# A change to a kernel

A Trainium2 kernel in raw Bass. Each change is traced through the code before it is run; then its result is given, and at the end why.

## The inputs

The reference program's inputs, by name, type and shape:

~~~text
L0_attn_x: float32 [8, 512, 128]
L0_ffn_weight: float32 [128, 128]
L1_attn_w_qkv: float32 [3072, 128]
L1_attn_w_out: float32 [128, 1024]
L1_attn_b_out: float32 [128]
L1_attn_ln_g: float32 [64]
L1_attn_ln_b: float32 [64]
L1_attn_w1: float32 [16, 64]
L1_attn_b1: float32 [16]
L1_attn_w2: float32 [1, 16]
L1_attn_b2: float32 [1]
L1_ffn_attn_norm_w: float32 [128]
L1_ffn_ffn_norm_w: float32 [128]
L1_ffn_wq: float32 [128, 128]
L1_ffn_wk: float32 [32, 128]
L1_ffn_wv: float32 [32, 128]
L1_ffn_wo: float32 [128, 128]
L1_ffn_gate_w: float32 [8, 128]
L1_ffn_expert_w: float32 [8, 128, 128]
~~~

## The kernel

This version passes the check below. Parts that the changes do not touch are left out, as marked.

~~~python
import concourse.bass as bass
from concourse import mybir
from contextlib import ExitStack
FP32 = mybir.dt.float32
BF16 = mybir.dt.bfloat16
ALU = mybir.AluOpType
ACT = mybir.ActivationFunctionType
AX = mybir.AxisListType
B, S, D = 8, 512, 128
R = 4
SEG = 64
TILES = B * R
CT = 8
CHUNKS = TILES // CT
DH, HEADS = 64, 16
# ... lines 16 to 18 left out
LOWEST = -3e38
HD4, KV4, NE = 8, 4, 8
# ... lines 21 to 23 left out
SLOTS = 6
EARLY = 2
# ... lines 26 to 28 left out
RMS_EPS = 1e-6
LN_EPS = 1e-5
# ... lines 31 to 33 left out
class Phase:
    def __init__(self, nc, ctx, tag=""):
        self.nc, self.ctx, self.tag, self.all_sems = nc, ctx, tag, []
    def sb(self, name, shape, dt=FP32):
        return self.ctx.enter_context(self.nc.sbuf_tensor(self.tag + name, shape, dt))
    def ps(self, name, shape, dt=FP32):
        return self.ctx.enter_context(self.nc.psum_tensor(self.tag + name, shape, dt))
    def sem(self, name):
# ... lines 42 to 46 left out
    def sems(self, names):
        return {n: self.sem(n) for n in names.split()}
def dilated_and_ternary_phase(nc, top, dram):
    with ExitStack() as ctx:
        ph = Phase(nc, ctx, "a_")
        sm = ph.sems(
            "loaded_first loaded zeroed ones eps ident_bf "
            "tern_abs tern_scale tern_steps tern_low tern_full part1 rest1 part2 parts parts_psum parts_out "
            "mean_w mean_w_out centred_psum centred "
            "s1_stats s1_mv s1_std s1_rstd s1_norm s1_n s1_nT_psum s1_nT s1_scores s1_E s1_sum s1_sq s1_O s1_ostats s1_omv "
            "s1_var s1_ostd s1_orstd s1_x s1_shift "
# ... lines 58 to 61 left out
        chunks = range(CHUNKS)
# ... lines 63 to 65 left out
        X = [top.X[:, tiles[c], :] for c in chunks]
# ... lines 67 to 79 left out
        mv = {s: small(f"mv_{s}", 2) for s in st}
# ... lines 81 to 92 left out
        scale = ph.sb("scale", [128, 1])
# ... lines 94 to 98 left out
        done = [c + 1 for c in chunks]
# ... lines 100 to 106 left out
        with nc.Block() as block:
# ... lines 108 to 113 left out
            def _(dve):
# ... lines 115 to 272 left out
                def norm3(c):
                    dve.wait_ge(sm["s3_std"], done[c])
                    nc.vector.reciprocal(rs3[c][:, :], std3[c][:, :]).then_inc(sm["s3_rstd"], 1)
# ... lines 276 to 282 left out
                def qnorm(c):
                    dve.wait_ge(sm["s3_qstd"], done[c])
                    nc.vector.reciprocal(qrs[c][:, :], qstd[c][:, :]).then_inc(sm["s3_qrstd"], 1)
# ... lines 286 to 289 left out
                def score(c):
# ... lines 291 to 295 left out
                    nc.vector.tensor_reduce(dots[c], weighed[c], AX.X, ALU.add).then_inc(sm["s3_sum"], 1)
# ... lines 297 to 312 left out
            def _(act):
                def root(out, src, ready, s, c, bias):
                    act.wait_ge(sm[ready], done[c])
                    nc.scalar.activation(out[c][:, :], src, ACT.Sqrt, bias=bias).then_inc(sm[s], 1)
                def by_channel(s, c):
                    act.wait_ge(sm[s + "T_psum"], done[c])
                    nc.scalar.activation(nT[c][:, :, :], PS[c][:, :, :], ACT.Copy).then_inc(sm[s + "T"], 1)
                def std_1(c):
                    root(std1, mv["s1_"][c][:, :, 1], "s1_mv", "s1_std", c, top.eps[:, :])
                def normalise1(c):
                    act.wait_ge(sm["s1_norm"], done[c])
                    for t in range(CT):
                        last = nc.scalar.activation(n[c][:, t, :], X[c][:, t, :], ACT.Identity,
                                                    bias=nb1[c][:, t:t + 1], scale=rs1[c][:, t:t + 1])
# ... lines 327 to 329 left out
                def exponential(c):
                    act.wait_ge(sm["zeroed"], done[c])
                    act.wait_ge(sm["s1_scores"], done[c])
                    for a in range(2):
                        seg = slice(SEG * a, SEG * a + SEG)
                        last = nc.scalar.activation(expS[c][seg, :, seg], PS[c][seg, :, seg], ACT.Exp,
                                                    scale=float(D) ** -0.5)
# ... lines 337 to 351 left out
                def normalise3(c):
                    act.wait_ge(sm["s3_qnorm"], done[c])
                    for t in range(CT):
                        last = nc.scalar.activation(z[c][:, t, :], PS[c][:, t, 0:DH], ACT.Identity,
                                                    bias=qnb[c][:, t:t + 1], scale=qrs[c][:, t:t + 1])
# ... lines 357 to 368 left out
                for c in chunks:
                    act.dma_start(X[c][:, :, :], dram["x"][:, tiles[c], :]).then_inc(x_in[c], 16)
                act.wait_ge(sm["eps"], 1)
# ... lines 372 to 382 left out
            def _(pool):
# ... lines 384 to 387 left out
                def normalise3(c):
                    pool.wait_ge(sm["s3_rstd"], done[c])
                    pool.wait_ge(sm["s1_O"], done[c])
                    pool.wait_ge(sm["ones"], 1 + CHUNKS)
# ... lines 392 to 396 left out
                nc.gpsimd.memset(top.eps[:, :], LN_EPS).then_inc(sm["eps"], 1)
# ... lines 398 to 403 left out
            def _(pe):
# ... lines 405 to 408 left out
                def mm(out, lhsT, rhs, start=True, stop=True):
                    return nc.tensor.matmul(out, lhsT, rhs, start=start, stop=stop)
# ... lines 411 to 446 left out
                def turned_weights():
# ... lines 448 to 451 left out
                    mm(centred, top.centre[:, :], top.w_qmeanT[:, :]).then_inc(sm["centred_psum"], 1)
# ... lines 453 to 472 left out
                def gate(c):
                    pe.wait_ge(sm["s3_H"], done[c])
                    pe.wait_ge(sm["ones"], done[c] + 1)
                    for t in range(CT):
                        last = mm(PS[c][:, 0, PROJ * t:PROJ * t + PROJ], HT[c][:, D * t:D * t + D], top.w1T[:, :])
                    last.then_inc(sm["s3_pre"], 1)
# ... lines 479 to 487 left out
def gated_attention_phase(nc, top, dram):
    with ExitStack() as ctx:
        ph = Phase(nc, ctx, "b_")
        sm = ph.sems(
# ... lines 492 to 504 left out
        gate = ph.sb("gate", [128, R, B])
# ... lines 506 to 521 left out
        PT = [top.O4[:, HEADS * Q:HEADS * Q + HEADS, :] for Q in range(NQ)]
# ... lines 523 to 525 left out
        HALF = HEADS // 4
        place = lambda h: h % 2 * (HEADS // 2) + h // 2
        bcast = lambda a, n: a.rearrange("p (t o) -> p t o", o=1).broadcast_to([128, a.shape[1], n])
        with nc.Block() as block:
# ... lines 530 to 535 left out
            def _(dve):
# ... lines 537 to 556 left out
                nc.vector.tensor_scalar(gden[:, :, :], egate[:, :, :], 1.0, None, ALU.add).then_inc(sm["gate_den"], 1)
                dve.wait_ge(sm["gate_den"], 1)
                nc.vector.reciprocal(gate[:, :, :], gden[:, :, :]).then_inc(sm["gate"], 1)
# ... lines 560 to 576 left out
                dve.wait_ge(sm["gate"], 1)
# ... lines 578 to 608 left out
                nc.vector.tensor_tensor(yu[:, :], ya[:, :], top.b_out[:, :], ALU.add).then_inc(sm["yu"], 1)
# ... lines 610 to 617 left out
                for Q in range(NQ):
                    dve.wait_ge(sm["diag_d"], Q + 1)
                    dve.wait_ge(sm["diag_a"], Q + 1)
                    nc.vector.tensor_reduce(dmax[Q][:, :], diag[Q][:, :, :], AX.X, ALU.max).then_inc(sm["dmax"], 1)
# ... lines 622 to 626 left out
                for Q in range(NQ):
                    dve.wait_ge(sm["probs"], Q + 1)
                    nc.vector.tensor_reduce(dsum[Q][:, :], diag[Q][:, :, :], AX.X, ALU.add).then_inc(sm["dsum"], 1)
# ... lines 630 to 634 left out
                    nc.vector.reciprocal(dsum[Q][:, :], dsum[Q][:, :]).then_inc(sm["rden"], 1)
# ... lines 636 to 654 left out
            def _(act):
                nc.scalar.activation(egate[:, :, :], top.score[:, :].rearrange("p (b r) -> p r b", r=R), ACT.Exp,
                                     scale=-1.0).then_inc(sm["exp_gate"], 1)
# ... lines 658 to 673 left out
            def _(pe):
                def mm(out, lhsT, rhs, start=True, stop=True):
                    return nc.tensor.matmul(out, lhsT, rhs, start=start, stop=stop)
# ... lines 677 to 738 left out
                for Q in range(NQ):
# ... lines 740 to 744 left out
                    for h in range(HEADS):
                        rows = slice(DH * (h % 2), DH * (h % 2) + DH)
                        at = place(h)
# ... lines 748 to 760 left out
                for Q in range(NQ):
# ... lines 762 to 766 left out
                    mm(y[:, D:2 * D], top.batch_rows[:, Q, :], yu[:, :]).then_inc(sm["Y_psum"], 1)
        ph.close()
def load_stack(sp, top, dram, b, u):
    c = b % 2
    sp.wait_ge(top.stored[b], 96)
    for a in range(2):
        at = slice(64 * a, 64 * a + SLOTS * HD4)
# ... lines 774 to 777 left out
def projection_phase(nc, top, dram):
    with ExitStack() as ctx:
        ph = Phase(nc, ctx, "c_")
        sm = ph.sems("rms_bias y_psum y_stats y_mv y_std y_rstd x y_shift shift x_stats x_mv std rstd norm a n4 aT_psum aT "
                     "q_psum k_psum v_psum q1 k1 qr kr q2 k2 q3 k3 v_ready zeroed ones")
        batches = range(B)
        two, three = range(2), range(3)
# ... lines 785 to 792 left out
        std, rs = small("std", 2, R), small("rs", 2, R)
        rms_bias = ph.sb("rms_bias", [128, 1])
        PY = [ph.ps(f"PY{c}", [128, R, D]) for c in two]
        PT = [ph.ps(f"PT{c}", [128, S]) for c in two]
        PQ = [ph.ps(f"PQ{c}", [128, S]) for c in two]
        PK = [ph.ps(f"PK{c}", [128, S]) for c in two]
        X, N4 = top.X, top.N4
        TURNS = range(-1, B + 3)
        def wait(eng, sem, value):
            if value > 0:
                eng.wait_ge(sem, value)
        with nc.Block() as block:
            @block.sync
            def _(sp):
                for n in batches:
                    c = n % 3
                    for slot, times, qpart, kpart in PAIRS:
                        sp.wait_ge(sm["q3"], n + 1)
                        sp.wait_ge(sm["k3"], n + 1)
                        sp.dma_start(dram["q_store"](n, slot, times), Qp[c][:, qpart:qpart + times, :])\
                            .then_inc(top.stored[n], 16)
                        sp.dma_start(dram["k_store"](n, slot, times),
                                     Kp[c][:, kpart:kpart + 1, :].broadcast_to([KVD, times, S]))\
                            .then_inc(top.stored[n], 16)
                    if n in (1, 2):
                        sp.wait_ge(sm["ones"], 2)
# ... lines 819 to 821 left out
            def _(pool):
                def normed(n):
                    pool.wait_ge(sm["norm"], n + 1)
# ... lines 825 to 835 left out
                nc.gpsimd.memset(rms_bias[:, :], RMS_EPS * LN_EPS).then_inc(sm["rms_bias"], 1)
# ... lines 837 to 847 left out
            def _(dve):
                def stats(src, st, mv, n, s):
                    for t in range(R):
                        last = nc.vector.bn_stats(st[n][:, t, :], src(t))
                    last.then_inc(sm[s + "stats"], 1)
                    dve.wait_ge(sm[s + "stats"], n + 1)
                    for t in range(R):
                        last = nc.vector.bn_aggr(mv[n][:, t, :], st[n][:, t, :])
                    last.then_inc(sm[s + "mv"], 1)
                def attended(n):
                    dve.wait_ge(sm["y_std"], n + 1)
                    nc.vector.reciprocal(y_rs[n][:, :], y_std[n][:, :]).then_inc(sm["y_rstd"], 1)
# ... lines 860 to 865 left out
                def shifts(n):
# ... lines 867 to 871 left out
                    nc.vector.tensor_tensor(top.shift[:, R * n:R * n + R], top.shift[:, R * n:R * n + R], y_sh[n][:, :],
                                            ALU.add).then_inc(sm["shift"], 1)
                def norm_scalars(n):
                    dve.wait_ge(sm["std"], n + 1)
                    nc.vector.reciprocal(rs[n][:, :, :], std[n][:, :, :]).then_inc(sm["rstd"], 1)
                    dve.wait_ge(sm["rstd"], n + 1)
                    dve.wait_ge(sm["x_mv"], n + 1)
                    nc.vector.scalar_tensor_tensor(out=nb[n][:, :], in0=x_mv[n][:, :, 0], scalar=-1.0,
                                                   in1=rs[n][:, 1, :], op0=ALU.mult, op1=ALU.mult)\
                        .then_inc(sm["norm"], 1)
# ... lines 882 to 909 left out
            def _(act):
                def normalise(n):
                    act.wait_ge(sm["norm"], n + 1)
                    wait(act, sm["aT_psum"], n - 1)
                    for t in range(R):
                        last = nc.scalar.activation(a[n % 2][:, t, :], X[:, R * n + t, :], ACT.Identity,
                                                    bias=nb[n][:, t:t + 1], scale=rs[n][:, 1, t:t + 1])
# ... lines 917 to 921 left out
                def deviations_x(n):
                    act.wait_ge(sm["x_mv"], n + 1)
                    nc.scalar.activation(std[n][:, 0, :], x_mv[n][:, :, 1], ACT.Sqrt, bias=top.eps[:, :])
                    nc.scalar.activation(std[n][:, 1, :], x_mv[n][:, :, 1], ACT.Sqrt, scale=1.0 + RMS_EPS,
                                         bias=rms_bias[:, :]).then_inc(sm["std"], 1)
                def by_channel(n):
                    act.wait_ge(sm["aT_psum"], n + 1)
                    wait(act, sm["v_psum"], n - 1)
                    nc.scalar.activation(aT[n % 2][:, :], PT[n % 2][:, :], ACT.Copy).then_inc(sm["aT"], 1)
                def first_parts(n):
                    if n >= 3:
                        act.wait_ge(top.stored[n - 3], 96)
                    for part, ps, s0, s1 in ((Kp, PK[n % 2][0:KVD, :], "k_psum", "k1"),
                                             (Qp, PQ[n % 2][:, :], "q_psum", "q1")):
                        act.wait_ge(sm[s0], n + 1)
                        nc.scalar.activation(part[n % 3][:, 0, :], ps, ACT.Copy).then_inc(sm[s1], 1)
                def second_parts(n):
                    for part, rest, sr, s2 in ((Kp, Kr, "kr", "k2"), (Qp, Qr, "qr", "q2")):
                        act.wait_ge(sm[sr], n + 1)
                        nc.scalar.activation(part[n % 3][:, 1, :], rest[n % 2][:, :], ACT.Copy).then_inc(sm[s2], 1)
# ... lines 942 to 956 left out
            def _(pe):
                def mm(out, lhsT, rhs, start=True, stop=True):
                    return nc.tensor.matmul(out, lhsT, rhs, start=start, stop=stop)
# ... lines 960 to 970 left out
                def by_channel(n):
                    pe.wait_ge(sm["a"], n + 1)
                    wait(pe, sm["v_ready"], n - 1)
                    at = PT[n % 2][:, :].rearrange("c (p r) -> c r p", r=R)
# ... lines 975 to 977 left out
                def project(n):
                    pe.wait_ge(sm["aT"], n + 1)
                    wait(pe, sm["kr"], n - 1)
                    mm(PK[n % 2][0:KVD, :], top.wk4T[:, :], aT[n % 2][:, :]).then_inc(sm["k_psum"], 1)
                    wait(pe, sm["qr"], n - 1)
                    mm(PQ[n % 2][:, :], top.wq4T[:, :], aT[n % 2][:, :]).then_inc(sm["q_psum"], 1)
                    for t in range(R):
                        last = mm(PT[n % 2][:, KVD * t:KVD * t + KVD], aT[n % 2][:, 128 * t:128 * t + 128],
                                  top.wv4T[:, :])
                    last.then_inc(sm["v_psum"], 1)
# ... lines 988 to 996 left out
wide = lambda a, n: a.rearrange("p (t o) -> p t o", o=1).broadcast_to([128, a.shape[1], n])
by_batch = lambda a: a.rearrange("p (b n) t -> p b (n t)", b=2)
def choose(nc, dve, top, c, logits):
    sm, best, logit, index, pick = top.moe, top.best[c], top.logit[c], top.index[c], top.pick[c]
    dve.wait_ge(sm["rrms"], c + 1)
    dve.wait_ge(sm["logits"], c + 1)
    nc.vector.tensor_tensor(logit[:, :, :], logits, wide(top.rr[c][:, :], NE), ALU.mult).then_inc(sm["scale"], 1)
    dve.wait_ge(sm["scale"], c + 1)
    for t in range(CT):
        last = nc.vector.max(best[:, t, :], logit[:, t, :])
    last.then_inc(sm["best"], 1)
    dve.wait_ge(sm["best"], c + 1)
    nc.vector.tensor_tensor(top.w[c][:, 0, :], best[:, :, 1], best[:, :, 0], ALU.subtract).then_inc(sm["diff"], 1)
    for t in range(CT):
        last = nc.vector.max_index(index[:, t, :], best[:, t, :], logit[:, t, :])
    last.then_inc(sm["index"], 1)
    dve.wait_ge(sm["index"], c + 1)
    nc.vector.tensor_copy(top.indexf[c][:, :, :], index[:, :, 0:2]).then_inc(sm["picks"], 1)
    dve.wait_ge(sm["picks"], c + 1)
    for j in range(2):
        last = nc.vector.tensor_tensor(
            pick[:, j, :, :], wide(top.indexf[c][:, :, j], NE),
            top.iota[:, 0:NE].rearrange("p (o e) -> p o e", o=1).broadcast_to([128, CT, NE]), ALU.is_equal)
    last.then_inc(sm["pick1"], 1)
def weigh(nc, dve, top, c):
    sm, w, pick = top.moe, top.w[c], top.pick[c]
    dve.wait_ge(sm["ediff"], c + 1)
    nc.vector.tensor_scalar(w[:, 2, :], w[:, 1, :], 1.0, None, ALU.add).then_inc(sm["wden"], 1)
    dve.wait_ge(sm["wden"], c + 1)
    nc.vector.reciprocal(w[:, 3, :], w[:, 2, :]).then_inc(sm["w1"], 1)
    dve.wait_ge(sm["w1"], c + 1)
    nc.vector.tensor_tensor(w[:, 2, :], w[:, 3, :], top.rr[c][:, :], ALU.mult).then_inc(sm["w2"], 1)
# ... lines 1029 to 1031 left out
    nc.vector.tensor_tensor(pick[:, 0, :, :], pick[:, 0, :, :], wide(w[:, 2, :], NE), ALU.mult).then_inc(sm["comb0"], 1)
    dve.wait_ge(sm["comb0"], c + 1)
    nc.vector.tensor_tensor(pick[:, 1, :, :], pick[:, 1, :, :], wide(w[:, 3, :], NE), ALU.mult).then_inc(sm["comb0b"], 1)
    dve.wait_ge(sm["comb0b"], c + 1)
    nc.vector.tensor_tensor(top.comb[c][:, :, :], pick[:, 0, :, :], pick[:, 1, :, :], ALU.add).then_inc(sm["comb"], 1)
    dve.wait_ge(sm["comb"], c + 1)
def exp_difference(nc, act, top, c):
    act.wait_ge(top.moe["diff"], c + 1)
    nc.scalar.activation(top.w[c][:, 1, :], top.w[c][:, 0, :], ACT.Exp).then_inc(top.moe["ediff"], 1)
def tokens_by_channel(nc, top, PA, src):
    for t in range(CT):
        last = nc.tensor.transpose(PA[:, t, :], src[:, t, :], top.ident[:, :])
    return last
def project(nc, pe, top, PA, c):
    pe.wait_ge(top.moe["oT"], c + 1)
    for t in range(CT):
        lhsT = top.oT[c][:, t // R, :].rearrange("d (p r) -> d r p", r=R)[:, t % R, :]
        last = nc.tensor.matmul(PA[:, t, :], lhsT, top.wo4T[:, :], start=True, stop=True)
    last.then_inc(top.moe["proj"], 1)
def gate(nc, pe, top, logits, c):
    pe.wait_ge(top.moe["hT"], c + 1)
    for t in range(CT):
        last = nc.tensor.matmul(logits[:, NE * t:NE * t + NE], top.oT[c][:, t // 4, 128 * (t % 4):128 * (t % 4) + 128],
                                top.gate_expT[:, 0:NE], start=True, stop=True)
    last.then_inc(top.moe["logits"], 1)
def causal_attention_phase(nc, top, dram):
    with ExitStack() as ctx:
        ph = Phase(nc, ctx, "d_")
        sm = ph.sems("mask_wide S S_max part1 rest1 part2 rest2 parts mT_psum mT ST P masked PV O_sb O_T O_raw rden O_tok half_power")
        two = range(2)
        RING = 3
        SPLIT_AT = HEADS // 2 - LEAD
        ROWS_UNIT = 3 * SPLIT_AT + 2
        rows_stored = [ph.sem(f"rows_stored{c}") for c in two]
        rows_in = [ph.sem(f"rows_in{c}") for c in two]
        Qs, Ks, stacks = top.Qs, top.Ks, top.stacks
        mx = [ph.sb(f"mx{c}", [128, QT, HEADS]) for c in two]
        rest = [ph.sb(f"rest{c}", [128, 2, QT, HEADS]) for c in two]
        m3 = [ph.sb(f"m3{c}", [128, QT, 3, HEADS], BF16) for c in two]
        mT = [ph.sb(f"mT{c}", [3 * HEADS, S], BF16) for c in two]
        P = [ph.sb(f"P{k}", [128, 2, PAIRW]) for k in range(4)]
        OT = [ph.sb(f"OT{k}", [128, S]) for k in two]
        Or = [ph.sb(f"Or{k}", [128, QT, 2, 4, HD4 + 1]) for k in two]
        rden = [ph.sb(f"rden{k}", [128, QT, 2, 4]) for k in two]
        wide_mask = ph.sb("wide_mask", [128, 512], BF16)
        masked_S = [ph.sb(f"masked_S{k}", [128, 512], BF16) for k in range(RING)]
        ring = ph.ps("pS", [128, RING, 512])
        pS = [ring[:, k, :] for k in range(RING)]
        pT = [ph.ps(f"pT{k}", [128, 2, 512]) for k in two]
        pO = ph.ps("pO", [128, S])
        pM = [pT[ROWS_UNIT % 2][0:3 * HEADS, j, S - 128:S].bitcast(BF16) for j in two]
        NS, NT, NG = 3 * HEADS, 3 * HEADS // 2, KV4
        ROWS = SLOTS * HD4
        WITH_MAX = ROWS + 3
        half = lambda a, n: slice(64 * a, 64 * a + n)
        ORDER = [8 * a + i for i in range(HEADS // 2) for a in two]
        P_AT = (0, 512, 896, 1152)
        def wait(eng, sem, value):
            if value > 0:
                eng.wait_ge(sem, value)
        def steps(step):
            for n in range(B):
                step(n, n // 2, n % 2, n < B - 1)
        def fills(pair):
            places = [2 * (pair + LEAD) + j for j in two]
            return [(1 + k // HEADS, k % HEADS, f) for f in range(3) for k in places]
        def others(n, m, c, ahead):
            return (n + 1, m + c, 1 - c) if ahead == 1 else (n + 2, m + 1, c)
        def fills_of(n, pair, unit):
            return [(ahead, k, f) for ahead, k, f in fills(pair)[2 * unit:2 * unit + 2] if n + ahead < B]
        def turn(pair, unit, at):
            g, off = divmod(3 * (pair - 2) + unit - 1 - at, 6)
            return None if off else (0 if g >= 0 else 1, g % NG)
        def turns(n, pair, unit, at):
            got = turn(pair, unit, at)
            if got is None or (got[0] == 0 and n == B) or (got[0] == 1 and n == 0):
# ... lines 1108 to 1114 stand in the diff
        O4 = [top.O4[:, CT * k:CT * k + CT, :] for k in range(EARLY)]
        CHUNK_TURNS = 11
        PE_STEPS = {1: "attention_by_channel", 4: "project", 7: "h_by_channel", 10: "gate"}
        DVE_STEPS = {2: "attention_by_channel", 5: "residual", 8: "h_by_channel", 9: "mean_square", 11: "choose", 16: "weigh"}
        ACT_STEPS, POOL_STEPS = {15: "exp_difference"}, {10: "inverse_root"}
        def early_steps(u, steps):
            return [(steps[u - CHUNK_TURNS * k], k) for k in range(EARLY) if u - CHUNK_TURNS * k in steps]
        everything = [(k + j, f) for k in range(0, HEADS, 2) for f in range(3) for j in two]
        fill_of = lambda k, f: 6 * (k // 2) + 2 * f + k % 2
        with nc.Block() as block:
            @block.sync
            def _(sp):
                def max_rows(n, m, c):
                    sp.wait_ge(sm["mT"], n + 1)
                    sp.dma_start(dram["m_store"](c), mT[c][:, :]).then_inc(rows_stored[c], 16)
                    sp.wait_ge(rows_stored[c], 16 * m + 16)
                    for a in two:
                        at = 64 * a + ROWS
                        sp.dma_start(Qs[c][at:at + 3, :, :], dram["m_load"](c, a))\
                            .then_inc(rows_in[c], 16)
                def step(n, m, c, more):
                    if more:
                        if n + 2 < B:
                            sp.wait_ge(sm["ST"], n * NT + NT // 2)
                            load_stack(sp, top, dram, n + 2, 0)
                        max_rows(n + 1, m if c == 0 else m + 1, 1 - c)
                        if n + 2 < B:
                            sp.wait_ge(sm["ST"], n * NT + NT)
                            load_stack(sp, top, dram, n + 2, 1)
# ... lines 1144 to 1146 left out
            def _(pool):
                def divide(n, g):
                    pool.wait_ge(sm["rden"], (n * NG + g) // 2 + 1)
                    k = g // 2
                    out_ = top.O4[:, QT * n:QT * n + QT, :].rearrange("p q (a x) -> p (q a) x", a=2)
# ... lines 1152 to 1156 left out
                def step(n, m, c, more):
                    for pair in range(HEADS // 2):
                        for unit in range(3):
# ... lines 1160 to 1163 left out
                            for at in ((P_AT[0],), (P_AT[1],), P_AT[2:])[unit]:
                                view = P[pair % 4][:, :, at:at + 128]
# ... lines 1166 to 1171 left out
                def early_turn(u):
                    for _, k in early_steps(u, POOL_STEPS):
                        pool.wait_ge(early["ms"], k + 1)
                        nc.gpsimd.tensor_tensor(top.rr[k][:, :], top.ms[k][:, :], half_power[:, :], ALU.pow)\
                            .then_inc(early["rrms"], 1)
                nc.gpsimd.memset(half_power[:, :], -0.5).then_inc(sm["half_power"], 1)
                pool.wait_ge(sm["half_power"], 1)
# ... lines 1179 to 1185 left out
            def _(dve):
                def maxima(n, c, some):
                    for k, f in some:
# ... lines 1189 to 1191 left out
                        for q, at in ((3, 0),) if f == 0 else ((2, 0),) if f == 1 else ((1, 0), (0, 256)):
                            w = 128 * q + 128
                            last = nc.vector.tensor_tensor_reduce(
                                out=out_[:, at:at + w], in0=src[:, at:at + w], in1=wide_mask[:, 512 - w:512],
                                scale=1.0, scalar=LOWEST, op0=ALU.add, op1=ALU.max,
# ... lines 1197 to 1211 left out
                def invert(n, g):
# ... lines 1213 to 1215 left out
                    nc.vector.reciprocal(rden[k][:, :, :, :], Or[k][:, :, :, :, HD4]).then_inc(sm["rden"], 1)
# ... lines 1217 to 1230 left out
                def early_turn(u):
                    for step, k in early_steps(u, DVE_STEPS):
                        if step == "attention_by_channel":
                            dve.wait_ge(early["oT_psum"], k + 1)
                            nc.vector.tensor_copy(top.oT[k][:, :, :], by_batch(PA)).then_inc(early["oT"], 1)
                        if step == "residual":
                            dve.wait_ge(early["proj"], k + 1)
                            nc.vector.tensor_tensor(h[k], PA, h[k], ALU.add).then_inc(early["h"], 1)
                        if step == "h_by_channel":
                            dve.wait_ge(early["hT_psum"], k + 1)
                            nc.vector.tensor_copy(top.oT[k][:, :, :], by_batch(PA)).then_inc(early["hT"], 1)
                        if step == "mean_square":
                            square = top.scratch.rearrange("p n (t d) -> p (n t) d", d=D)
                            dve.wait_ge(early["h"], k + 1)
                            nc.vector.tensor_tensor(square, h[k], h[k], ALU.mult).then_inc(early["squared"], 1)
                            dve.wait_ge(early["squared"], k + 1)
                            nc.vector.tensor_reduce(top.sq[k][:, :], square, AX.X, ALU.add).then_inc(early["sq"], 1)
                            dve.wait_ge(early["sq"], k + 1)
                            nc.vector.tensor_scalar(top.ms[k][:, :], top.sq[k][:, :], 1.0 / D, RMS_EPS, ALU.mult, ALU.add)\
                                .then_inc(early["ms"], 1)
# ... lines 1251 to 1267 left out
            def _(act):
# ... lines 1269 to 1282 left out
                def evacuate(n, g):
                    act.wait_ge(sm["PV"], n * NG + g + 1)
                    wait(act, sm["O_T"], n * NG + g - 1)
                    nc.scalar.activation(OT[g % 2][:, :], pO[:, :], ACT.Copy).then_inc(sm["O_sb"], 1)
                def step(n, m, c, more):
                    for pair in range(HEADS // 2):
                        for unit in range(3):
# ... lines 1290 to 1295 left out
                            nc.scalar.activation(P[pair % 4][:, :, P_AT[unit]:P_AT[unit] + w],
                                                 pT[(3 * pair + unit) % 2][:, :, 0:w], ACT.Exp,
                                                 scale=float(HD4) ** -0.5).then_inc(sm["P"], 1)
# ... lines 1299 to 1316 left out
            def _(pe):
                def mm(out, lhsT, rhs, start=True, stop=True):
                    return nc.tensor.matmul(out, lhsT, rhs, start=start, stop=stop)
                def first(n, m, c, some):
                    for k, f in some:
# ... lines 1322 to 1324 left out
                        wait(pe, sm["S_max"], n * NS + fill - RING + 1)
# ... lines 1326 to 1347 left out
                def values(n, g, kt):
# ... lines 1349 to 1352 left out
                    for j in range(4):
                        last = mm(pO[32 * j:32 * j + 32, 128 * kt:S], top.V4[:, n * QT + kt, 2 * (j % 2) + g // 2, :],
# ... lines 1355 to 1381 left out
                                    first(*others(n, m, c, ahead), [(k, f)])
                            outputs(n, m, c, pair, unit)
                            if not more:
                                early_turn(3 * pair + unit)
                def early_turn(u):
                    for step, k in early_steps(u, PE_STEPS):
                        if step == "attention_by_channel":
                            pe.wait_ge(sm["S_max"], B * NS)
                            pe.wait_ge(sm["O_tok"], 2 * (NG // 2) * (k + 1))
                            wait(pe, early["hT"], k)
                            tokens_by_channel(nc, top, PA, O4[k]).then_inc(early["oT_psum"], 1)
                        if step == "project":
                            project(nc, pe, top, PA, k)
                        if step == "h_by_channel":
                            pe.wait_ge(early["h"], k + 1)
                            tokens_by_channel(nc, top, PA, h[k]).then_inc(early["hT_psum"], 1)
                        if step == "gate":
                            wait(pe, early["scale"], k)
                            gate(nc, pe, top, logits, k)
                first(0, 0, 0, everything)
                rows(0, 0)
                first(1, 0, 1, everything[:6 * LEAD])
                steps(step)
                for pair, unit in LAST_TURNS:
                    outputs(B, B // 2, 0, pair, unit)
                    early_turn(3 * HEADS // 2 + 3 * pair + unit)
        ph.close()
# ... lines 1409 to 1415 stand in the diff
        small = lambda name, *shape, dt=FP32: [ph.sb(f"{name}{c}", [128, *shape], dt) for c in chunks]
        oT = top.oT
        hT = oT
        moe = small("moe", CT, D)
        rs, std = (small(name, CT) for name in ("rs", "std"))
        comb = top.comb
# ... lines 1422 to 1495 stand in the diff
                        .then_inc(sm["shift"], 1)
# ... lines 1497 to 1502 stand in the diff
                    if LAG <= u < TILES + LAG:
                        sum_tile(u - LAG)
                    for step, c in due(u, DVE_STEPS):
# ... lines 1506 to 1543 stand in the diff
                for u in TURNS:
                    if 0 <= u < TILES and u % 2:
                        act.wait_ge(early["comb"], u // CT + 1)
                        act.wait_ge(sm["exp_psum"], u + 1)
# ... lines 1548 to 1554 stand in the diff
                        if step == "attention_by_channel":
                            attention_by_channel(c)
                        if step == "h_by_channel":
                            h_by_channel(c)
                        if step == "mean_square":
# ... lines 1560 to 1567 stand in the diff
            def _(pe):
# ... lines 1569 to 1596 stand in the diff
        top = Phase(nc, ctx)
        top.X = top.sb("X", [128, TILES, D])
        top.N3 = top.sb("N3", [128, TILES, D])
        top.N4 = top.N3
        top.V4 = top.sb("V4", [128, TILES, KV4, VW])
        top.shift = top.sb("shift", [128, TILES])
        top.O4 = top.sb("O4", [128, TILES, D])
        top.Qs = [top.sb(f"Qs{c}", [128, HEADS // 2, S], BF16) for c in range(2)]
# ... lines 1605 to 1610 stand in the diff
        small = lambda name, *shape, dt=FP32: [top.sb(f"{name}{c}", [128, CT, *shape], dt) for c in range(CHUNKS)]
        top.sq, top.ms, top.rr = (small(name) for name in ("sq", "ms", "rr"))
        top.best, top.logit, top.index = small("best", 8), small("logit", NE), small("index", 8, dt=mybir.dt.uint32)
        top.indexf, top.comb = small("indexf", 2), small("comb", NE)
        top.pick = [top.sb(f"pick{c}", [128, 2, CT, NE]) for c in range(CHUNKS)]
        top.w = [top.sb(f"weights{c}", [128, 4, CT]) for c in range(CHUNKS)]
        top.stacks = [[top.sem(f"stacks{c}{u}") for u in range(2)] for c in range(2)]
        top.ident = top.sb("ident", [128, 128])
        top.ident_bf = top.sb("ident_bf", [128, 128], BF16)
        top.eps = top.sb("eps", [128, 1])
        top.eps_rms = top.sb("eps_rms", [128, 1])
        top.hadamard = top.sb("hadamard", [128, D])
        top.centre = top.sb("centre", [128, D])
        top.ternT = top.sb("ternT", [128, 3, D], BF16)
        top.w_qmeanT = top.sb("w_qmeanT", [128, DH])
        top.ln_gb = top.sb("ln_gb", [DH, 2])
        top.w1T = top.sb("w1T", [DH + 1, PROJ])
        top.w2 = top.sb("w2", [128, PROJ])
        top.b2 = top.sb("b2", [128, 1])
        top.score = top.sb("score", [128, TILES])
        top.w_qkvT = top.sb("w_qkvT", [128, 3 * HEADS * DH])
        top.w_outT = top.sb("w_outT", [128, HEADS // 2, D])
        top.b_out = top.sb("b_out", [B, D])
        top.iota = top.sb("iota", [128, TOP_K + 1])
        top.iota_col = top.sb("iota_col", [128, 1])
        top.batch_rows = top.sb("batch_rows", [B, 2, 128])
        top.batch_rows_bf = top.sb("batch_rows_bf", [B, 2, 128], BF16)
        top.first_row = top.sb("first_row", [128, 128])
        top.lower_f = top.sb("lower_f", [128, 128])
        top.lower = top.sb("lower", [128, 128], BF16)
        top.ones_bf = top.sb("ones_bf", [128, 128], BF16)
        spare = top.w_qkvT[:, :].rearrange("p (k n t) -> p k n t", k=3, n=2)
        top.oT = [spare[:, 0, :, :], spare[:, 1, :, :], spare[:, 2, :, :],
                  top.w_outT[:, :, :].rearrange("p (n a) d -> p n (a d)", n=2)]
        top.scratch = top.oT[2]
        top.selT = [top.sb(f"selT{Q}", [128, S]) for Q in range(2)]
        top.Y = [top.sb(f"Y{Q}", [128, D]) for Q in range(2)]
        top.yU = [top.sb(f"yU{Q}", [128, D]) for Q in range(2)]
        top.qkv4T = top.sb("qkv4T", [128, D + 2 * KVD])
        top.wq4T, top.wk4T, top.wv4T = (top.qkv4T[:, 0:D], top.qkv4T[:, D:D + KVD], top.qkv4T[:, D + KVD:D + 2 * KVD])
        top.wo4T = top.sb("wo4T", [128, D])
        top.gate_expT = top.sb("gate_expT", [128, NE + NE * D])
        top.norm_w = top.sb("norm_w", [128, 2])
        top.mask_f = top.sb("mask_f", [128, 128])
        top.mask_bf = top.sb("mask_bf", [128, 128], BF16)
# ... lines 1656 to 1715 left out
~~~

## The check

Each version is built for the chip and then run in the instruction-level simulator with its race detector on. The run must end, and the outputs must be finite and agree with the reference within bounds. A version can fail by a data race, a semaphore race, a deadlock, NaN or inf, wrong values, a read of memory that it has not written, or a refusal by the build. The simulator fills memory that was never written with NaN and refuses most reads of bytes that still belong to an earlier tile. The race detector takes semaphore waits and drains, with what follows from them, as order. Queue order serves between TensorE's matmuls and transposes, except in the row-tile case below; on another engine it does not order a compute instruction's write after an earlier compute instruction's read, whatever the distance. It also counts as data races, when nothing orders them, two engines on one PSUM bank and 32-partition quadrant, reads included; two matmuls from different row tiles of one tiling mode into one bank and quadrant; and two Pool instructions in which different Q7 cores both read or both write the same 16 partitions, the cores being counted from each operand's start partition. A wait on an engine's compute instruction covers its earlier compute instructions. Most reads of SBUF or PSUM bytes last written under another tensor's name are refused, padding included.

## Change 1, to the kernel above

~~~diff
--- before.py
+++ after.py
@@ -1108,7 +1108,7 @@
                 return []
             return [(n - got[0], got[1], got[0])]
         LAST_TURNS = [(u // 3, u % 3) for u in range(9)]
-        early, half_power = top.moe, ph.sb("half_power", [128, CT])
+        early, half_power = top.moe, top.half_power
         PA = ring[:, 0:2, :].rearrange("p a (t d) -> p (a t) d", d=D)
         logits = ring[:, 2, 0:CT * NE]
         h = [top.N4[:, CT * k:CT * k + CT, :] for k in range(EARLY)]
@@ -1409,7 +1409,7 @@
 def experts_phase(nc, top, dram, out):
     with ExitStack() as ctx:
         ph = Phase(nc, ctx, "e_")
-        sm = ph.sems("sq rms exp_psum scaled_d scaled_a halved summed total stats mv std rstd shift norm y out stored")
+        sm = ph.sems("sq exp_psum scaled_d scaled_a halved summed total stats mv var rstd shift norm y y_last out out_last stored")
         early = top.moe
         chunks = range(CHUNKS)
         two = range(2)
@@ -1422,74 +1422,99 @@
         st, mv = small("st", CT, 6), small("mv", CT, 2)
         T = [ph.sb(f"T{k}", [128, NE, D]) for k in range(2)]
         T += [top.Qs[k][:, 0:4, :].bitcast(FP32).rearrange("p a (b d) -> p (a b) d", d=D) for k in two]
-        PA = [ph.ps(f"PA{k}", [128, CT, D]) for k in two]
-        PE_ = [ph.ps(f"PE{k}", [128, NE, D]) for k in two]
+        PA = ph.ps("PA", [128, CT, D])
+        RING = 3
+        PE_ = [ph.ps(f"PE{k}", [128, NE, D]) for k in range(RING)]
+        LAST = CHUNKS - 1
+        HALF = CT // 2
+        scaled = lambda u: (sm["scaled_a" if u % 2 else "scaled_d"], u // 2 + 1)
         X = [top.X[:, CT * c:CT * c + CT, :] for c in chunks]
         h = [top.N4[:, CT * c:CT * c + CT, :] for c in chunks]
         O4 = [top.O4[:, CT * c:CT * c + CT, :] for c in chunks]
         LAG = 2
-        PE_STEPS = {-11: "attention_by_channel", -9: "project", -7: "h_by_channel", -5: "gate"}
-        DVE_STEPS = {-8: "residual", -4: "choose", -2: "weigh", 11: "total", 13: "normalise"}
-        ACT_STEPS = {-10: "attention_by_channel", -7: "mean_square", -6: "h_by_channel", -3: "exp_difference",
-                     12: "deviation", 13: "normalise"}
-        TURNS = range(TILES + 6)
+        PE_STEPS = {-8: "attention_by_channel", -7: "project", -5: "h_by_channel", -4: "gate"}
+        DVE_STEPS = {-6: "residual", -3: "choose", -1: "weigh", 6: "total_first", 10: "total", 12: "normalise"}
+        ACT_STEPS = {-8: "attention_by_channel", -6: "mean_square", -5: "h_by_channel", -2: "exp_difference",
+                     12: "normalise"}
+        POOL_STEPS = {-5: "inverse_root", 11: "deviation"}
+        TURNS = range(TILES + 5)
         def due(u, steps):
             return [(steps[u - CT * c], c) for c in chunks if u - CT * c in steps and (c >= EARLY or u >= CT * c)]
         with nc.Block() as block:
             @block.sync
             def _(sp):
-                for c in chunks:
+                for c in chunks[:LAST]:
                     sp.wait_ge(sm["out"], c + 1)
                     sp.dma_start(out[:, CT * c:CT * c + CT, :], moe[c][:, :, :]).then_inc(sm["stored"], 16)
-                sp.wait_ge(sm["stored"], 16 * CHUNKS)
+                for n, half in enumerate((slice(HALF, CT), slice(0, HALF))):
+                    sp.wait_ge(sm["out_last"], n + 1)
+                    at = slice(CT * LAST + half.start, CT * LAST + half.stop)
+                    sp.dma_start(out[:, at, :], moe[LAST][:, half, :]).then_inc(sm["stored"], 16)
+                sp.wait_ge(sm["stored"], 16 * (LAST + 2))
             @block.gpsimd
             def _(pool):
                 def finish(c):
                     pool.wait_ge(sm["y"], c + 1)
                     nc.gpsimd.tensor_tensor(moe[c][:, :, :], h[c][:, :, :], X[c][:, :, :], ALU.add)\
                         .then_inc(sm["out"], 1)
-                for u in range(TILES):
-                    pool.wait_ge(sm["scaled_a" if u % 2 else "scaled_d"], u // 2 + 1)
-                    nc.gpsimd.tensor_tensor(T[u % 4][:, 0:NE // 2, :], T[u % 4][:, 0:NE // 2, :],
-                                            T[u % 4][:, NE // 2:NE, :], ALU.add).then_inc(sm["halved"], 1)
-                    if u > CT and u % CT == 7:
-                        finish(u // CT - 1)
-                finish(CHUNKS - 1)
+                def inverse_root(c):
+                    pool.wait_ge(sm["sq"], c - EARLY + 1)
+                    nc.gpsimd.tensor_scalar(top.ms[c][:, :], top.sq[c][:, :], 1.0 / D, RMS_EPS, ALU.mult, ALU.add)\
+                        .then_inc(early["ms"], 1)
+                    pool.wait_ge(early["ms"], c + 1)
+                    nc.gpsimd.tensor_tensor(top.rr[c][:, :], top.ms[c][:, :], top.half_power[:, :], ALU.pow)\
+                        .then_inc(early["rrms"], 1)
+                def deviation(c):
+                    pool.wait_ge(sm["mv"], c + 2 if c == LAST else c + 1)
+                    nc.gpsimd.tensor_scalar(std[c][:, :], mv[c][:, :, 1], 1.0, LN_EPS, ALU.mult, ALU.add)\
+                        .then_inc(sm["var"], 1)
+                    pool.wait_ge(sm["var"], c + 1)
+                    nc.gpsimd.tensor_tensor(rs[c][:, :], std[c][:, :], top.half_power[:, :], ALU.pow)\
+                        .then_inc(sm["rstd"], 1)
+                for u in TURNS:
+                    if 1 <= u <= TILES:
+                        sem, count = scaled(u - 1)
+                        pool.wait_ge(sem, count)
+                        product = T[(u - 1) % 4]
+                        nc.gpsimd.tensor_tensor(product[:, 0:NE // 2, :], product[:, 0:NE // 2, :],
+                                                product[:, NE // 2:NE, :], ALU.add).then_inc(sm["halved"], 1)
+                    for step, c in due(u, POOL_STEPS):
+                        if step == "inverse_root":
+                            inverse_root(c)
+                        if step == "deviation":
+                            deviation(c)
+                    if u > CT and u % CT == 6 and u // CT - 2 in chunks:
+                        finish(u // CT - 2)
             @block.vector
             def _(dve):
                 def residual(c):
                     dve.wait_ge(early["proj"], c + 1)
-                    nc.vector.tensor_tensor(h[c][:, :, :], PA[c % 2][:, :, :], h[c][:, :, :], ALU.add)\
+                    nc.vector.tensor_tensor(h[c][:, :, :], PA[:, :, :], h[c][:, :, :], ALU.add)\
                         .then_inc(early["h"], 1)
-                def inverse_root(c):
-                    dve.wait_ge(sm["rms"], c - 1)
-                    nc.vector.reciprocal(top.rr[c][:, :], top.ms[c][:, :]).then_inc(top.moe["rrms"], 1)
                 def scale_tile(u):
                     dve.wait_ge(sm["exp_psum"], u + 1)
                     if u >= 4:
                         dve.wait_ge(sm["summed"], u - 3)
-                    nc.vector.tensor_tensor(T[u % 4][:, :, :], PE_[0][:, :, :], wide(comb[u // CT][:, u % CT, :], D),
+                    nc.vector.tensor_tensor(T[u % 4][:, :, :], PE_[u % RING][:, :, :], wide(comb[u // CT][:, u % CT, :], D),
                                             ALU.mult).then_inc(sm["scaled_d"], 1)
                 def sum_tile(u):
                     dve.wait_ge(sm["halved"], u + 1)
                     nc.vector.tensor_reduce(moe[u // CT][:, u % CT, :],
                                             T[u % 4][:, 0:NE // 2, :].rearrange("p e d -> p d e"),
                                             AX.X, ALU.add).then_inc(sm["summed"], 1)
-                def total(c):
-                    dve.wait_ge(sm["summed"], c * CT + CT)
-                    nc.vector.tensor_tensor(h[c][:, :, :], h[c][:, :, :], moe[c][:, :, :], ALU.add)\
+                def total(c, at, done):
+                    dve.wait_ge(sm["summed"], CT * c + at.stop)
+                    nc.vector.tensor_tensor(h[c][:, at, :], h[c][:, at, :], moe[c][:, at, :], ALU.add)\
                         .then_inc(sm["total"], 1)
-                    dve.wait_ge(sm["total"], c + 1)
-                    for t in range(CT):
+                    dve.wait_ge(sm["total"], done)
+                    for t in range(at.start, at.stop):
                         last = nc.vector.bn_stats(st[c][:, t, :], h[c][:, t, :])
                     last.then_inc(sm["stats"], 1)
-                    dve.wait_ge(sm["stats"], c + 1)
-                    for t in range(CT):
+                    dve.wait_ge(sm["stats"], done)
+                    for t in range(at.start, at.stop):
                         last = nc.vector.bn_aggr(mv[c][:, t, :], st[c][:, t, :])
                     last.then_inc(sm["mv"], 1)
                 def normalise(c):
-                    dve.wait_ge(sm["std"], c + 1)
-                    nc.vector.reciprocal(rs[c][:, :], std[c][:, :]).then_inc(sm["rstd"], 1)
                     dve.wait_ge(sm["rstd"], c + 1)
                     nc.vector.scalar_tensor_tensor(out=std[c][:, :], in0=mv[c][:, :, 0], scalar=-1.0,
                                                    in1=rs[c][:, :], op0=ALU.mult, op1=ALU.mult)\
@@ -1497,6 +1522,19 @@
                     dve.wait_ge(sm["shift"], c + 1)
                     nc.vector.tensor_tensor(std[c][:, :], std[c][:, :], top.shift[:, CT * c:CT * c + CT], ALU.add)\
                         .then_inc(sm["norm"], 1)
+                def finish_last():
+                    c = LAST
+                    dve.wait_ge(sm["norm"], c + 1)
+                    for t in range(HALF, CT):
+                        last = nc.vector.tensor_scalar(h[c][:, t, :], h[c][:, t, :], rs[c][:, t:t + 1], std[c][:, t:t + 1],
+                                                       ALU.mult, ALU.add)
+                    last.then_inc(sm["y_last"], 1)
+                    dve.wait_ge(sm["y_last"], 1)
+                    nc.vector.tensor_tensor(moe[c][:, HALF:CT, :], h[c][:, HALF:CT, :], X[c][:, HALF:CT, :], ALU.add)\
+                        .then_inc(sm["out_last"], 1)
+                    dve.wait_ge(sm["y"], c + 1)
+                    nc.vector.tensor_tensor(moe[c][:, 0:HALF, :], h[c][:, 0:HALF, :], X[c][:, 0:HALF, :], ALU.add)\
+                        .then_inc(sm["out_last"], 1)
                 for u in TURNS:
                     if 0 <= u < TILES and u % 2 == 0:
                         scale_tile(u)
@@ -1506,38 +1544,34 @@
                         if step == "residual":
                             residual(c)
                         if step == "choose":
-                            inverse_root(c)
-                            choose(nc, dve, top, c, PA[c % 2][:, 0, 0:CT * NE].rearrange("p (t e) -> p t e", e=NE))
+                            choose(nc, dve, top, c, PA[:, 0, 0:CT * NE].rearrange("p (t e) -> p t e", e=NE))
                         if step == "weigh":
                             weigh(nc, dve, top, c)
+                        if step == "total_first" and c == LAST:
+                            total(c, slice(0, HALF), c + 1)
                         if step == "total":
-                            total(c)
+                            total(c, slice(HALF if c == LAST else 0, CT), c + 2 if c == LAST else c + 1)
                         if step == "normalise":
                             normalise(c)
+                            if c == LAST:
+                                finish_last()
             @block.scalar
             def _(act):
                 def attention_by_channel(c):
                     act.wait_ge(early["oT_psum"], c + 1)
-                    nc.scalar.activation(oT[c][:, :, :], by_batch(PA[c % 2][:, :, :]), ACT.Copy).then_inc(early["oT"], 1)
+                    nc.scalar.activation(oT[c][:, :, :], by_batch(PA[:, :, :]), ACT.Copy).then_inc(early["oT"], 1)
                 def h_by_channel(c):
                     act.wait_ge(early["hT_psum"], c + 1)
-                    nc.scalar.activation(hT[c][:, :, :], by_batch(PA[c % 2][:, :, :]), ACT.Copy).then_inc(early["hT"], 1)
+                    nc.scalar.activation(hT[c][:, :, :], by_batch(PA[:, :, :]), ACT.Copy).then_inc(early["hT"], 1)
                 def mean_square(c):
                     act.wait_ge(early["h"], c + 1)
                     for t in range(CT):
                         last = nc.scalar.activation(moe[c][:, t, :], h[c][:, t, :], ACT.Square,
                                                     accum_out=top.sq[c][:, t:t + 1])
                     last.then_inc(sm["sq"], 1)
-                    act.wait_ge(sm["sq"], c - EARLY + 1)
-                    nc.scalar.activation(top.ms[c][:, :], top.sq[c][:, :], ACT.Sqrt, scale=1.0 / D, bias=top.eps_rms[:, :])\
-                        .then_inc(sm["rms"], 1)
-                def deviation(c):
-                    act.wait_ge(sm["mv"], c + 1)
-                    nc.scalar.activation(std[c][:, :], mv[c][:, :, 1], ACT.Sqrt, bias=top.eps[:, :])\
-                        .then_inc(sm["std"], 1)
                 def normalise(c):
                     act.wait_ge(sm["norm"], c + 1)
-                    for t in range(CT):
+                    for t in range(HALF if c == LAST else CT):
                         last = nc.scalar.activation(h[c][:, t, :], h[c][:, t, :], ACT.Identity,
                                                     bias=std[c][:, t:t + 1], scale=rs[c][:, t:t + 1])
                     last.then_inc(sm["y"], 1)
@@ -1548,7 +1582,7 @@
                         if u >= 4:
                             act.wait_ge(sm["summed"], u - 3)
                         for e in range(NE):
-                            last = nc.scalar.activation(T[u % 4][:, e, :], PE_[1][:, e, :], ACT.Copy,
+                            last = nc.scalar.activation(T[u % 4][:, e, :], PE_[u % RING][:, e, :], ACT.Copy,
                                                         scale=comb[u // CT][:, u % CT, e:e + 1])
                         last.then_inc(sm["scaled_a"], 1)
                     for step, c in due(u, ACT_STEPS):
@@ -1560,8 +1594,6 @@
                             mean_square(c)
                         if step == "exp_difference":
                             exp_difference(nc, act, top, c)
-                        if step == "deviation":
-                            deviation(c)
                         if step == "normalise":
                             normalise(c)
             @block.tensor
@@ -1569,28 +1601,29 @@
                 def mm(out_, lhsT, rhs, start=True, stop=True):
                     return nc.tensor.matmul(out_, lhsT, rhs, start=start, stop=stop)
                 def attention_by_channel(c):
-                    tokens_by_channel(nc, top, PA[c % 2], O4[c]).then_inc(early["oT_psum"], 1)
+                    pe.wait_ge(early["scale"], c)
+                    tokens_by_channel(nc, top, PA, O4[c]).then_inc(early["oT_psum"], 1)
                 def h_by_channel(c):
                     pe.wait_ge(early["h"], c + 1)
-                    tokens_by_channel(nc, top, PA[c % 2], h[c]).then_inc(early["hT_psum"], 1)
+                    tokens_by_channel(nc, top, PA, h[c]).then_inc(early["hT_psum"], 1)
                 tokens = lambda c, t: hT[c][:, t // 4, 128 * (t % 4):128 * (t % 4) + 128]
                 for u in TURNS:
                     if 0 <= u < TILES:
-                        if u >= 2:
-                            pe.wait_ge(sm["scaled_a" if u % 2 else "scaled_d"], u // 2)
+                        if u >= RING:
+                            pe.wait_ge(*scaled(u - RING))
                         for a in two:
-                            last = mm(PE_[u % 2][:, 4 * a:4 * a + 4, :], tokens(u // CT, u % CT),
+                            last = mm(PE_[u % RING][:, 4 * a:4 * a + 4, :], tokens(u // CT, u % CT),
                                       top.gate_expT[:, NE + 512 * a:NE + 512 * a + 512])
                         last.then_inc(sm["exp_psum"], 1)
                     for step, c in due(u, PE_STEPS):
                         if step == "attention_by_channel":
                             attention_by_channel(c)
                         if step == "project":
-                            project(nc, pe, top, PA[c % 2], c)
+                            project(nc, pe, top, PA, c)
                         if step == "h_by_channel":
                             h_by_channel(c)
                         if step == "gate":
-                            gate(nc, pe, top, PA[c % 2][:, 0, :], c)
+                            gate(nc, pe, top, PA[:, 0, :], c)
         ph.close()
 def sandwich(nc, dram, out):
     with ExitStack() as ctx:
@@ -1605,6 +1638,7 @@
         top.Ks = [top.sb(f"Ks{c}", [128, KV4 // 2, S], BF16) for c in range(2)]
         top.Qp = [top.sb(f"Qp{c}", [128, 3, S], BF16) for c in range(3)]
         top.Kp = [top.sb(f"Kp{c}", [KVD, 3, S], BF16) for c in range(3)]
+        top.half_power = top.sb("half_power", [128, CT])
         top.stored = [top.sem(f"stored{n}") for n in range(B)]
         top.moe = top.sems("oT_psum oT proj h squared sq ms rrms hT_psum hT logits scale best diff index picks pick1 ediff wden "
                            "w1 w2 comb0 comb0b comb")
~~~

### Trace

1. The diff, hunk by hunk.
 - Line 1108: `half_power` in the d_ phase becomes `top.half_power` ([128, 8] fp32, 32 bytes per partition).
 - Line 1409: e_ semaphores lose `rms` and `std`, and gain `var`, `y_last`, `out_last`.
 - Line 1422: `PA` goes from two buffers to one, and `PE_` from two to `RING` = 3. Step tables move, `POOL_STEPS` is added, and `TURNS` goes from TILES+6 to TILES+5. The sync stores are split for chunk 3. Pool gains `inverse_root`, `deviation` and a new schedule for `finish`, and loses the trailing `finish(CHUNKS - 1)`. DVE's `total` takes a slice and a count.
 - Line 1497: DVE gains `finish_last`.
 - Lines 1506 and 1548: single `PA`; ACT loses `deviation` and the two roots; `normalise` covers half of chunk 3.
 - Line 1569: PE uses one `PA`, a ring of three, and a wait on `early["scale"]`.
 - Line 1605: `top.half_power` is allocated.

2. `half_power`. Pool runs `nc.gpsimd.memset(half_power[:, :], -0.5).then_inc(sm["half_power"], 1)` and waits on it in d_, now writing the tensor named `top.half_power`. The e_ phase reads it under that same name, on Pool. It is [128, 8], matching `top.ms[c]` and `rs[c]`. Written before read.

3. PSUM space. `PA` is 8 × 128 × 4 = 4096 bytes, two banks; each `PE_` is 8 × 128 × 4 = 4096 bytes, two banks. 2 + 3 × 2 = 8 banks, which equals 16 KiB per partition. It fits exactly, as the old 2 × 2 + 2 × 2 did. Each matmul writes `4 * a:4 * a + 4`, 512 columns, one bank.

4. Can the single `PA` be overwritten while read? For chunk 2, PE at turn 8 waits `early["scale"]` ≥ 2, given by the two early `choose` calls, then transposes into `PA`. ACT copies it out after `oT_psum` ≥ 3; `project` waits `oT` ≥ 3; DVE's residual waits `proj` ≥ 3; the h transposes wait `h` ≥ 3; `gate` waits `hT` ≥ 3; `choose` reads the logits after `logits` ≥ 3 and increments `scale` to 3. Chunk 3 starts at turn 16 with `pe.wait_ge(early["scale"], c)`, value 3, and `choose(2)` is at DVE turn 13. Every writer follows the previous reader, so no bank conflict arises.

5. Ring of `PE_`. `pe.wait_ge(*scaled(u - RING))`: u = 3 waits `scaled_d` ≥ 1 (tile 0), u = 4 waits `scaled_a` ≥ 1 (tile 1), u = 31 waits `scaled_d` ≥ 15 (tile 28). Tile u-3 was the last reader of slot u % 3. Readers index `PE_[u % RING]` after `exp_psum` ≥ u + 1. Closed by those counts.

6. `T[u % 4]`: writers wait `summed` ≥ u - 3, which covers tile u-4. Pool halves tile u-1 after `scaled(u - 1)`, and DVE's `sum_tile` waits `halved`. The slots are ordered.

7. `inverse_root(2)` at turn 11 waits `sq` ≥ 1, set by ACT's `mean_square(2)` at turn 10. `ms` and `rrms` stand at 2 from d_, so Pool takes `ms` to 3, waits 3, and takes `rrms` to 3; `choose(2)` at DVE turn 13 waits 3. For chunk 3 all become 4 (`sq` 2). The counts agree, with one incrementing engine in this phase.

8. Counts for `total`, `stats`, `mv`: chunk 0 at turn 10 gives 1, chunk 1 at 18 gives 2, chunk 2 at 26 gives 3, the first half of chunk 3 at 30 gives 4, the second half at 34 gives 5. The `done` arguments are 1, 2, 3, 4, 5. The first half waits `summed` ≥ 28, and `sum_tile(28)` precedes it in turn 30; the second waits 32, and `sum_tile(31)` was turn 33. `deviation(3)` at turn 35 waits `mv` ≥ 5, and `normalise` is at turn 36, the last of `range(37)`.

9. Does `deviation` race on `std`? Pool writes it, waits `var`, and writes `rs`. DVE rewrites `std[c]` only after `rstd` ≥ c + 1. Ordered.

10. `finish_last`: DVE normalises tiles 4 to 7 after `norm` ≥ 4, waits `y_last`, and adds into `moe[3]`; the first half waits `y` ≥ 4, the fourth ACT `normalise`. The ACT half is 0 to 3, so no tile is shared. `out_last` reaches 2 and sync waits 1, then 2 in the same half order. That side ends.

11. Who increments `out`? Only Pool's `finish`. Sync runs `for c in chunks[:LAST]`, so c = 0, 1, 2, and waits `out` ≥ 1, 2, 3. Pool's call is `if u > CT and u % CT == 6 and u // CT - 2 in chunks: finish(u // CT - 2)`. Does that yield three calls? TILES is 8 × 4 = 32 and CT is 8, so `TURNS = range(TILES + 5)` is 0 to 36.
 - u = 6 fails `u > CT`.
 - u = 14: 1 - 2 = -1, not in range(4).
 - u = 22: 2 - 2 = 0, `finish(0)`.
 - u = 30: 3 - 2 = 1, `finish(1)`.
 - u = 38 would be `finish(2)`, but the loop ends at 36.

12. Is `finish(2)` issued elsewhere? The old trailing `finish(CHUNKS - 1)` is removed, and the Pool body goes straight from this condition to `@block.vector`. `finish_last` sets `c = LAST`, chunk 3, and increments `out_last`, not `out`. So `out` stops at 2, while sync's third wait asks for 3. Sync never reaches the stores of chunks 2 and 3, and the final `stored` ≥ 16 × 5 = 80 cannot be met either.

13. Could something fail earlier? Semaphores grow by one in e_, and `top` grows by 32 bytes, with d_ losing 32. The new Pool operations use SBUF only, with `mult`, `add` and `pow`, the last already used by Pool. The d_ phase otherwise keeps its order. No race appeared in steps 4 to 10.

14. Weighing: PSUM rotation, counts and the new Pool roots close by their waits. The missing third `finish` is certain on every schedule, since it is fixed when the Python loop is unrolled. The forecast is that all other engines finish and sync hangs on `sm["out"]` ≥ 3.

Verdict before the run: it deadlocks (chance of passing: 3 in 100).

### Result

The version deadlocked.

~~~text
DeadlockException: Deadlock detected!
simulate(): machine quiescent with 5 timeline(s) still parked — deadlock:
  Core 0: SP is stuck at I-7988 (DMACopy, kernel.py:1448): e_out (Sem151) is 2 and must be >= 3. Everything found on this core that adds to it has run; PL I-8079 (TensorTensor, kernel.py:1458) is the last in program order.
  Core 0: ACT is stuck at I-8808 (EventSemaphore, just after kernel.py:1575): barrier_Pool_Activation_PE_DVE_SP_release (Sem97) is 0 and must be >= 1. PL I-8817 (EventSemaphore, just before kernel.py:45) would add 4, but comes 1 instruction after I-8816, where PL is stuck; 1 more instruction would add to it.
  Core 0: DVE is stuck at I-8812 (EventSemaphore, just after kernel.py:1536): barrier_Pool_Activation_PE_DVE_SP_release (Sem97) is 0 and must be >= 1. PL I-8817 (EventSemaphore, just before kernel.py:45) would add 4, but comes 1 instruction after I-8816, where PL is stuck; 1 more instruction would add to it.
  Core 0: PL is stuck at I-8816 (EventSemaphore, just before kernel.py:45): barrier_Pool_Activation_PE_DVE_SP_gather (Sem96) is 3 and must be >= 4. SP I-8813 (Drain, just after kernel.py:1452) would add 1, but comes 4 instructions after I-7988, where SP is stuck; 4 more instructions would add to it.
  Core 0: PE is stuck at I-8810 (EventSemaphore, just after kernel.py:1602): barrier_Pool_Activation_PE_DVE_SP_release (Sem97) is 0 and must be >= 1. PL I-8817 (EventSemaphore, just before kernel.py:45) would add 4, but comes 1 instruction after I-8816, where PL is stuck; 1 more instruction would add to it.
~~~

## Trying a fix

Steps 11 and 12 found this fault. The SP line shows `e_out` at 2 where sync's third store needs 3; Pool's last addition to it, I-8079, is `finish(1)`. The four engines at barrier semaphores only wait for SP. A repair must supply `finish(2)` on Pool, once.

~~~diff
--- before.py
+++ after.py
@@ -1486,4 +1486,5 @@
                     if u > CT and u % CT == 6 and u // CT - 2 in chunks:
                         finish(u // CT - 2)
+                finish(LAST - 1)
             @block.vector
             def _(dve):
~~~

`finish(LAST - 1)` waits for `y` at 3 and brings `out` to 3, so sync passes its third wait; three stores and two half stores give `stored` 80. Nothing earlier on Pool moves, and before the closing barrier no engine needs Pool after turn 36 except sync, so no new cycle arises. The remaining risk is a race or a wrong value that the deadlock hid; the waits recounted in the trace speak against it. Chance of passing: 90 in 100.

The patched version passed the check.

The pass confirms that the third `finish` was all that was missing, and shows no race or wrong value behind the deadlock; no chip run was made. The patch cures the fault. It gives up placing chunk 2's final add inside the turn loop: `finish(2)` now follows `deviation(3)` of turn 35 in Pool's queue. Lengthening `TURNS` to reach u = 38 is another place to mend, untested.

## Why change 1 failed

The deciding rule is in the code: a `wait_ge` passes only when the increments made so far add up to at least its value, and each `finish` adds 1. Before the change, three calls in the loop at u = 15, 23 and 31 and a trailing `finish(CHUNKS - 1)` gave one increment per chunk. A chip would hang too (not run): the Trainium skill's page "Debugging Trainium Hangs" lists unsatisfiable semaphore waits as a usual cause.

The trace in hindsight. The cause was right, and steps 11 and 12 decided it. Step 14's "all other engines finish and sync hangs" is false as worded: five timelines are parked, with PL at the gather and PE, ACT and DVE at the release of the closing barrier, after their phase work. The other counts hold on recounting: `scaled_d` ≥ 15 for u = 31, `mv` 5, `stored` 80, eight PSUM banks. Step 4's early `choose` calls rest partly on left-out lines. The patched version's pass shows no race among the orders that steps 4 to 10 recounted.

To carry over. When a change alters the turns at which a loop makes a call that increments a semaphore, the loop's range, or such a call outside the loop, list the turns that satisfy the condition within the range, add the calls outside the loop, and compare the number of increments with the highest wait on that semaphore.
